# A change to a kernel

A Trainium2 kernel in raw Bass. Each change is traced through the code before it is run; then its result is given, and at the end why.

## The inputs

From the reference program:

~~~python
kernel_name = 'mk_seq_postln_d1_jaxref_r4_b8af93'
~~~

The reference program's inputs, by name, type and shape:

~~~text
L0_attn_x: float32 [16, 512, 256]
L0_attn_Wqkv: float32 [256, 768]
L0_attn_bqkv: float32 [768]
L0_attn_Wout: float32 [256, 256]
L0_attn_bout: float32 [256]
L0_attn_Wgate: float32 [256, 256]
L0_attn_bgate: float32 [256]
L0_attn_pos_bias: float32 [40, 16]
L0_ffn_rw1: float32 [256, 1024]
L0_ffn_rb1: float32 [1024]
L0_ffn_rw2: float32 [1024, 8]
L0_ffn_rb2: float32 [8]
L0_ffn_ew1: float32 [8, 256, 1024]
L0_ffn_eb1: float32 [8, 1024]
L0_ffn_ew2: float32 [8, 1024, 256]
L0_ffn_eb2: float32 [8, 256]
~~~

## The kernel

This version passes the check below. Parts that the changes do not touch are left out, as marked.

~~~python
import concourse.bass as bass
from concourse import mybir
from contextlib import ExitStack
FP32 = mybir.dt.float32
F16 = mybir.dt.float16
U32 = mybir.dt.uint32
I32 = mybir.dt.int32
ALU = mybir.AluOpType
ACT = mybir.ActivationFunctionType
AX = mybir.AxisListType
P = 128
B, N, D, H = 16, 512, 256, 16
HD = D // H
TILES = N // P
# ... lines 15 to 19 left out
E, CAP, FF = 8, 1024, 1024
HT = FF // P
TOK = B * N
SLOTS = E * CAP
LN_EPS = 1e-5
# ... lines 25 to 27 left out
DROPPED = 65536.0
PAIRS = H // 2
STACK = 64
MROW = 3 * HD
KST = MROW + 1
VW = 2 * HD + 1
COL = {0: 0, 1: 512, 3: 896, 2: 1024}
# ... lines 35 to 60 stand in the diff
        self.eng, self.passed = eng, passed
    def wait_ge(self, sem, value):
        self.eng.wait_ge(sem, value)
# ... lines 64 to 82 stand in the diff
    if not isinstance(value, int) or value > 0:
        eng.wait_ge(sem, value)
def iterations():
    return range(-2, B + 2)
def gp_table():
    table = {}
    count = [0] * GP_BANKS
    for it in iterations():
        u = 0
        for slot in range(H):
            for stage, part in SLOTS_OF[slot]:
                for k in range(UNITS.get((stage, part), 0)):
                    if 0 <= it + AHEAD[stage] < B:
                        table[it, stage, part, k] = (u % GP_BANKS, count[u % GP_BANKS])
                        count[u % GP_BANKS] += 1
# ... lines 98 to 104 stand in the diff
        return GP[n.c - AHEAD[stage], stage, part, k]
    bank, before = GP[FIRST_LOOP, stage, part, k]
    it = n.shift(-AHEAD[stage])
    return bank, it.at(GP_PER, before - FIRST_LOOP * GP_PER)
def run_iterations(eng, name, head, part, tail=None):
    plan = [[] for _ in range(H)]
    for slot in range(H):
        for stage, p in SLOTS_OF[slot]:
            if stage in part:
                at = slot + (0 if name == "pe" else LATER.get((name, stage, p), 1))
                plan[at % H].append((at // H, stage, p))
    def one(it):
        for k in range(H):
            head(it, k)
            for late, stage, p in plan[k]:
                n = it.shift(AHEAD[stage] - late)
                if n.in_range():
                    part[stage](n, p)
            if tail:
                tail(it, k)
    for c in range(-2, FIRST_LOOP):
        one(Batch(None, c))
    with eng.Fori(FIRST_LOOP // 2, (LAST_LOOP + 1) // 2) as i:
        one(Batch(i, 0))
        one(Batch(i, 1))
    for c in range(LAST_LOOP + 1, B + 2):
        one(Batch(None, c))
# ... lines 132 to 134 left out
def build(nc, x, Wqkv, bqkv, Wout, bout, Wgate, bgate, pos_bias,
# ... lines 136 to 147 left out
    eo = dram("eo", (SLOTS, D), FP32)
    outer = ExitStack()
    with outer:
# ... lines 151 to 153 left out
        gslot = keep("gslot", [P, TOK // P * 2], U32)
# ... lines 155 to 158 left out
def attention(nc, g):
    ctx = ExitStack()
    with ctx:
        def sb(name, shape, dt):
            return ctx.enter_context(nc.sbuf_tensor(name, shape, dt))
        def pb(name, shape, dt):
            return ctx.enter_context(nc.psum_tensor(name, shape, dt))
        def sem(name):
            return ctx.enter_context(nc.semaphore(name))
        ident, gslot, gweight = g["ident"], g["gslot"], g["gweight"]
# ... lines 169 to 191 left out
        taken = sb("taken", [P, E], FP32)
        xin = sb("xin", [P, TILES, D], FP32)
        x16 = sb("x16", [P, 2, TILES, D], F16)
# ... lines 195 to 213 left out
        stats = sb("stats", [P, TILES, 6], FP32)
        mv = sb("mv", [P, TILES, 2], FP32)
        veps = sb("veps", [P, TILES], FP32)
        halfneg = sb("halfneg", [P, TILES], FP32)
        rstd = sb("rstd", [P, TILES], FP32)
# ... lines 219 to 228 left out
        rpos = sb("rpos", [P, TILES, E], FP32)
        rover = sb("rover", [P, TILES, E], FP32)
        rprod = sb("rprod", [P, TILES, 2, E], FP32)
        rslot = sb("rslot", [P, TILES, 2], FP32)
        sidx = sb("sidx", [P, TILES, 2], U32)
        rkeep = sb("rkeep", [P, TILES, 2], FP32)
        rdiff = sb("rdiff", [P, TILES], FP32)
        rexp = sb("rexp", [P, TILES], FP32)
        rprob = sb("rprob", [P, TILES, 2], FP32)
# ... lines 238 to 243 left out
        xh_ready, xl_ready = sem("xh_ready"), sem("xl_ready")
# ... lines 245 to 255 left out
        o_drained = sem("o_drained")
        og_step, og_ready, og_hi, og_lo = sem("og_step"), sem("og_ready"), sem("og_hi"), sem("og_lo")
        nmr_ready = sem("nmr_ready")
        xres_ready, ln_step, var_ready, veps_ready = sem("xres_ready"), sem("ln_step"), sem("var_ready"), sem("veps_ready")
# ... lines 260 to 266 stand in the diff
            bank, before = gp_slot(n, stage, part, k)
            eng.wait_ge(gp_full[bank], before + 1)
            return gp[bank]
        def drained(eng, n, stage, part, k):
            bank, before = gp_slot(n, stage, part, k)
            eng.wait_ge(gp_drained[bank], before + 1)
        def gp_done(instruction, n, stage, part, k):
            instruction.then_inc(gp_drained[gp_slot(n, stage, part, k)[0]], 1)
        def feat_used_by_proj(eng, n):
            ahead = n.shift(2)
            full(eng, ahead if ahead.in_range() else Batch(None, B - 1), "proj", "vg1", 1)
        def feat_used_before_proj(eng, n):
            if n.i is not None or n.c >= 3:
                full(eng, n.shift(-3), "rout", "h3", 1)
            elif n.c >= 1:
                full(eng, n.shift(-1), "proj", "vg1", 1)
        def split_done(eng, n, h):
            mine = [g for g in range(H) if (g in POOL_HEADS) == (h in POOL_HEADS)]
            eng.wait_ge(plo_pool if h in POOL_HEADS else plo_dve, n.at(len(mine), mine.index(h) + 1))
        def split_weights(eng, engine, n, h):
            eng.wait_ge(exp_ready, n.at(H, h + 1))
            engine.tensor_tensor(p16[:, h % 2, 1, :], sc[:, h % 2, :], p16[:, h % 2, 0, :],
                                 ALU.subtract).then_inc(plo_pool if h in POOL_HEADS else plo_dve, 1)
# ... lines 290 to 294 left out
        def _(sync):
            sp = Apart(sync, sp_passed)
            def load_x(n):
                wait(sp, xh_ready, n.at(1))
                wait(sp, xl_ready, n.at(1))
                sync.dma_start(xin[:, :, :], g["x_rows"][bass.ds(n.at(N), N), :].rearrange("(t p) d -> p t d", p=P)).then_inc(x_loaded, 16)
            def head(n, h):
# ... lines 302 to 305 left out
                if h == 9:
                    if n.i is not None or n.c > 0:
                        drained(sp, n.shift(-1), "outp", "w", 1)
                    sync.dma_start(xres[:, :, :], g["x_rows"][bass.ds(n.at(N), N), :].rearrange("(t p) d -> p t d", p=P)).then_inc(xres_loaded, 16)
            def proj(n, part):
# ... lines 311 to 314 left out
                if w == 0:
                    wait(sp, stack_in[n.par], n.half(192))
# ... lines 317 to 331 left out
            def maxp(n, part):
# ... lines 333 to 335 left out
                sync.dma_start(m_dram[n.par], mT[:, :]).then_inc(m_stored, 16)
                sp.wait_ge(m_stored, n.at(16, 16))
                for e in range(2):
                    r = STACK * e + MROW
                    sync.dma_start(qs[n.par][r:r + 1, :, :], m_dram[n.par][PAIRS * e:PAIRS * (e + 1), :].unsqueeze(0)).then_inc(m_in[n.par], 16)
            def outp(n, part):
                if part == "y":
                    sp.wait_ge(y_ready, n.at(4, 4))
                    sync.dma_start(xln[bass.ds(n.at(N), N), :].rearrange("(t p) d -> p t d", p=P), y32[:, :, :]).then_inc(y_stored, 16)
# ... lines 345 to 347 left out
            sp.wait_ge(y_stored, 16 * B)
        @block.tensor
        def _(pe):
            def unit(n, stage, part, k):
                bank, before = gp_slot(n, stage, part, k)
                wait(pe, gp_drained[bank], before)
                return gp[bank], gp_full[bank]
            def transposes(n, stage, part, k, src):
                bank, is_full = unit(n, stage, part, k)
                view = bank[:, :].bitcast(F16)
                for c in range(CT):
                    for t in range(TILES):
                        last = nc.tensor.transpose(view[:, c * N + t * P:c * N + (t + 1) * P], src(t, c), ident[:, :])
                last.then_inc(is_full, 1)
# ... lines 362 to 366 left out
            def scores(n, h):
                p, e = h // 2, h % 2
                rows = slice(STACK * e, STACK * e + KST)
                if h == 0:
                    pe.wait_ge(m_in[n.par], n.half(32, 32))
                for k, js in enumerate(((0,), (1, 3), (2,))):
                    bank, before = st_slot(n, h, k)
                    wait(pe, st_drained[bank], before)
# ... lines 375 to 380 left out
            def values(n, h):
# ... lines 382 to 384 left out
                if h % 2 == 0:
                    wait(pe, o_drained, n.at(PAIRS, h // 2))
                for i in range(TILES):
                    for j in range(i + 1):
                        c = COL[j] + P * (i - j)
                        nc.tensor.matmul(opv[:, h % 2, i, :], p16[:, h % 2, 0, c:c + P], vs[n.par][:, j, h, :],
                                         start=(j == 0), stop=False, skip_group_check=True)
                        last = nc.tensor.matmul(opv[:, h % 2, i, 0:HD + 1], p16[:, h % 2, 1, c:c + P], vs[n.par][:, j, h, 0:HD + 1],
                                                start=False, stop=(j == i), skip_group_check=True)
                last.then_inc(pv_done, 1)
            def head(it, k):
# ... lines 396 to 411 stand in the diff
                              bank[:, :]).then_inc(is_full, 1)
                else:
                    for t in range(2 * int(part[2]), 2 * int(part[2]) + 2):
                        bank, is_full = unit(n, "proj", part, t % 2)
                        last = terms(lambda a, c: featT[:, a, c, P * t:P * (t + 1)], lambda b, c: wvg[:, b, c, :], bank[:, :])
                        last.then_inc(is_full, 1)
            def maxp(n, part):
                if part == "t":
                    bank, is_full = unit(n, "maxp", "t", 0)
                    drained(pe, n, "maxp", "far3", 0)
# ... lines 422 to 428 left out
                if part == "near0":
                    pe.wait_ge(stack_in[n.par], n.half(192, 192))
# ... lines 431 to 459 left out
            def outp(n, part):
# ... lines 461 to 465 left out
                elif part == "w":
                    drained(pe, n, "outp", "t", 0)
                    drained(pe, n, "outp", "t", 1)
# ... lines 469 to 474 left out
            def rout(n, part):
# ... lines 476 to 480 left out
                else:
                    if part == "h0":
                        drained(pe, n, "rout", "t", 0)
                        drained(pe, n, "rout", "t", 1)
# ... lines 485 to 489 left out
            def rank(n, part):
                if part == "l":
                    bank, is_full = unit(n, "rank", "l", 0)
                    pe.wait_ge(hid_lo, n.at(HT, HT))
                    for t in range(TILES):
                        for ht in range(HT):
                            nc.tensor.matmul(bank[:, 16 * t:16 * t + 16], hid16[:, 0, ht, P * t:P * (t + 1)], wr2[:, ht, :],
                                             start=(ht == 0), stop=False, skip_group_check=True)
                            last = nc.tensor.matmul(bank[:, 16 * t:16 * t + E], hid16[:, 1, ht, P * t:P * (t + 1)], wr2[:, ht, 0:E],
                                                    start=False, stop=(ht == HT - 1), skip_group_check=True)
                    last.then_inc(is_full, 1)
                elif part == "c":
                    bank, is_full = unit(n, "rank", "c", 0)
                    pe.wait_ge(chosen_ready, n.at(1, 1))
                    for t in range(TILES):
                        for s in range(t + 1):
                            nc.tensor.matmul(bank[:, E * t:E * (t + 1)], (before_mat if s == t else ones_mat)[:, :], chosen[:, s, :],
                                             start=(s == 0), stop=(s == t))
                    for s in range(TILES):
# ... lines 509 to 515 stand in the diff
                act.wait_ge(pv_done, n.at(H, h + 1))
                if h == 1:
                    wait(act, og_step, n.at(4, -1))
                nc.scalar.copy(ob[:, :, h - 1:h + 1, :].rearrange("q i h c -> q h i c"), opv[:, :, :, :]).then_inc(o_drained, 1)
            def weights(n, h):
                bank, before = st_slot(n, h, 2)
                act.wait_ge(st_drained[bank], before + 1)
                wait(act, pv_done, n.at(H, h - 1))
                nc.scalar.activation(p16[:, h % 2, 0, :], sc[:, h % 2, :], ACT.Exp)
                nc.scalar.activation(sc[:, h % 2, :], sc[:, h % 2, :], ACT.Exp).then_inc(exp_ready, 1)
            def tail(it, k):
                if head_at(it, k):
                    weights(*head_at(it, k))
                if k % 2 == 1 and head_at(it, k - 2):
                    evacuate_values(*head_at(it, k - 2))
            def transposed(n, stage, used):
                for i in range(2):
                    bank = full(act, n, stage, PART_OF_T[stage], i)
# ... lines 534 to 552 stand in the diff
                        gp_done(nc.scalar.activation(rows32[:, u, :], bank[:, :], ACT.Identity, bias=bqk[:, u:u + 1], scale=scale),
                                n, "proj", part, u % 2)
                else:
                    for t in range(2 * int(part[2]), 2 * int(part[2]) + 2):
                        drained(act, n, "proj", part, t % 2)
                        if t == 0:
                            wait(act, og_ready, n.at(1, -1))
                        nc.scalar.activation(eg[n.par][:, H * t:H * (t + 1), :].rearrange("q h d -> q (h d)"), vg32[:, t % 2, D:2 * D],
                                             ACT.Exp, scale=-1.0).then_inc(eg_ready, 1)
            def gate(n, part):
                if part == "mul":
                    act.wait_ge(og_ready, n.at(1, 1))
                    nc.scalar.copy(og16[:, 0, :, :].rearrange("q t d -> q (t d)"), og[:, :, :].rearrange("q a d -> q (a d)")).then_inc(og_hi, 1)
            def outp(n, part):
                if part == "t":
                    transposed(n, "outp", lambda: feat_used_by_proj(act, n))
                elif part == "y":
                    act.wait_ge(nmr_ready, n.at(1, 1))
                    wait(act, scattered, n.at(128))
                    for t in range(TILES):
                        nc.scalar.activation(y32[:, t, :], y32[:, t, :], ACT.Identity, bias=nmr[:, t:t + 1], scale=rstd[:, t:t + 1]).then_inc(y_ready, 1)
                    act.wait_ge(y_ready, n.at(4, 4))
                    nc.scalar.copy(y16[:, :, 0:D], y32[:, :, :]).then_inc(yh_ready, 1)
            def rout(n, part):
                if part == "t":
                    transposed(n, "rout", lambda: full(act, n, "outp", "w", 1))
                else:
                    for k in range(2):
                        ht = 2 * int(part[1]) + k
                        bank = full(act, n, "rout", part, k)
                        wait(act, hid_lo, n.at(HT, ht - 3))
                        if ht == 0:
                            act.wait_ge(qk_split, n.at(4, 12) if n.i is not None else min(n.at(4, 12), 4 * B))
                        if ht == 0 and (n.i is not None or n.c > 0):
                            full(act, n.shift(-1), "rank", "l", 0)
                        nc.scalar.activation(hid16[:, 0, ht, :], bank[:, :], ACT.Relu, bias=br1[:, ht:ht + 1], scale=1.0 / WS)
                        gp_done(nc.scalar.activation(rows32[:, ht % 4, :], bank[:, :], ACT.Relu, bias=br1[:, ht:ht + 1], scale=1.0 / WS),
                                n, "rout", part, k)
            def rank(n, part):
# ... lines 592 to 598 stand in the diff
            def biases(n, h):
                p, e = h // 2, h % 2
                if head_at(n, h - 2):
                    split_done(dve, *head_at(n, h - 2))
                for k, js in enumerate(((0,), (1, 3), (2,))):
# ... lines 604 to 610 left out
            def head(it, k):
# ... lines 612 to 615 left out
            def proj(n, part):
                if part[:2] == "vg":
                    for t in range(2 * int(part[2]), 2 * int(part[2]) + 2):
                        bank = full(dve, n, "proj", part, t % 2)
                        wait(dve, v_split, n.at(4, t - 1))
                        wait(dve, eg_ready, n.at(4, t - 1))
                        gp_done(nc.vector.scalar_tensor_tensor(vg32[:, t % 2, :], bank[:, :], 1.0 / WS, bvg[:, :], ALU.mult, ALU.add),
                                n, "proj", part, t % 2)
            def gate(n, part):
# ... lines 625 to 627 left out
                if part[:3] == "sum":
                    if half == 0:
                        wait(dve, og_lo, n.at(1))
# ... lines 631 to 636 left out
                    last.then_inc(og_step, 1)
                elif part[:3] == "inv":
                    dve.wait_ge(og_step, n.at(4, 2 * half + 1))
                    v = oden[:, :, :].rearrange("q (i h) d -> q i (h d)", h=H)[:, :, PAIRS * HD * half:PAIRS * HD * (half + 1)]
                    nc.vector.reciprocal(v, v).then_inc(og_step, 1)
                else:
                    dve.wait_ge(og_step, n.at(4, 4))
                    nc.vector.tensor_tensor(og[:, :, :], og[:, :, :], oden[:, :, :], ALU.mult).then_inc(og_ready, 1)
            def maxp(n, part):
                if part == "t":
                    bank = full(dve, n, "maxp", "t", 0)
                    wait(dve, m_stored, n.at(16))
# ... lines 649 to 664 left out
            def outp(n, part):
                if part == "w":
                    wait(dve, y_stored, n.at(16))
                    wait(dve, yh_ready, n.at(1))
# ... lines 669 to 673 left out
                    for u in range(2):
                        drained(dve, n, "outp", "w", u)
                    for t in range(TILES):
                        nc.vector.bn_stats(stats[:, t, :], y32[:, t, :]).then_inc(ln_step, 1)
                    alone.wait_ge(ln_step, n.at(TILES, TILES))
                    for t in range(TILES):
                        nc.vector.bn_aggr(mv[:, t, :], stats[:, t, :]).then_inc(var_ready, 1)
                elif part == "y":
                    dve.wait_ge(yh_ready, n.at(1, 1))
                    nc.vector.tensor_tensor(y16[:, :, D:2 * D], y32[:, :, :], y16[:, :, 0:D], ALU.subtract).then_inc(yl_ready, 1)
            def rout(n, part):
                if part[0] == "h":
                    for k in range(2):
                        ht = 2 * int(part[1]) + k
# ... lines 688 to 694 stand in the diff
                if part == "l":
                    bank = full(dve, n, "rank", "l", 0)
                    pairs = bank[:, 0:16 * TILES].rearrange("q (t k e) -> q t k e", t=TILES, k=2)
                    step(1, nc.vector.scalar_tensor_tensor(lg[:, :, :], pairs[:, :, 1, :], 1.0 / WS, br2[:, :, :], ALU.mult, ALU.add))
                    gp_done(nc.vector.scalar_tensor_tensor(lg[:, :, :], pairs[:, :, 0, :], 1.0 / WS, lg[:, :, :], ALU.mult, ALU.add), n, "rank", "l", 0)
                    drained(alone, n, "rank", "l", 0)
# ... lines 701 to 706 left out
                    step(4, nc.vector.tensor_copy(topf[:, :, :], topi[:, :, 0:2]))
                    step(5, nc.vector.tensor_tensor(onehot[:, :, :, :], expert_id[:, :].unsqueeze(1).unsqueeze(1).to_broadcast([P, TILES, 2, E]),
                                                    topf[:, :, :].unsqueeze(3).to_broadcast([P, TILES, 2, E]), ALU.is_equal))
                    nc.vector.tensor_tensor(chosen[:, :, :], onehot[:, :, 0, :], onehot[:, :, 1, :], ALU.add).then_inc(chosen_ready, 1)
# ... lines 711 to 720 stand in the diff
                    step(11, nc.vector.tensor_reduce(rslot[:, :, :], rprod[:, :, :, :], AX.X, ALU.add))
                    wait(dve, scattered, n.at(128))
# ... lines 723 to 733 stand in the diff
            rprob_ready = sem("rprob_ready")
            run_iterations(dve, "dve", head, dict(proj=proj, maxp=maxp, gate0=gate, gate=gate, outp=outp, rout=rout, rank=rank))
        @block.gpsimd
        def _(gpsimd):
            pool = Apart(gpsimd, pool_passed)
            def proj(n, part):
                if part[:2] == "qk":
                    for u in range(2 * int(part[2]), 2 * int(part[2]) + 2):
                        drained(pool, n, "proj", part, u % 2)
                        nc.gpsimd.tensor_tensor(qk16[:, 1, u, :], rows32[:, u, :], qk16[:, 0, u, :], ALU.subtract).then_inc(qk_split, 1)
                elif part[:2] == "vg":
                    wait(pool, pv_done, n.at(H, -H))
                    for t in range(2 * int(part[2]), 2 * int(part[2]) + 2):
                        drained(pool, n, "proj", part, t % 2)
                        v = vg32[:, t % 2, 0:D].rearrange("q (h d) -> q h d", h=H)
                        nc.gpsimd.tensor_copy(vs[n.par][:, t, :, 0:HD], v).then_inc(v_hi, 1)
                        pool.wait_ge(v_hi, n.at(4, t + 1))
                        nc.gpsimd.tensor_tensor(vs[n.par][:, t, :, HD + 1:VW], v, vs[n.par][:, t, :, 0:HD], ALU.subtract).then_inc(v_split, 1)
            def outp(n, part):
                if part == "t":
                    pool.wait_ge(xres_loaded, n.at(16, 16))
                    nc.gpsimd.tensor_tensor(xres[:, :, :], xres[:, :, :], g_bo, ALU.add).then_inc(xres_ready, 1)
                elif part == "w":
                    pool.wait_ge(var_ready, n.at(TILES, TILES))
                    nc.gpsimd.tensor_scalar(veps[:, :], mv[:, :, 1], LN_EPS, 0.0, ALU.add, ALU.max)
                    nc.gpsimd.tensor_scalar(nmr[:, :], mv[:, :, 0], -1.0, 0.0, ALU.mult, ALU.add).then_inc(veps_ready, 1)
                    pool.wait_ge(veps_ready, n.at(1, 1))
                    nc.gpsimd.tensor_tensor(rstd[:, :], veps[:, :], halfneg[:, :], ALU.pow).then_inc(rstd_ready, 1)
                    pool.wait_ge(rstd_ready, n.at(1, 1))
                    nc.gpsimd.tensor_tensor(nmr[:, :], nmr[:, :], rstd[:, :], ALU.mult).then_inc(nmr_ready, 1)
            def split(n, part):
                pool.wait_ge(xh_ready, n.at(1, 1))
                nc.gpsimd.tensor_tensor(x16[:, 1, :, :], xin[:, :, :], x16[:, 0, :, :], ALU.subtract).then_inc(xl_ready, 1)
            def rank(n, part):
                if part[0] == "s":
# ... lines 769 to 773 left out
                    for k in range(2):
                        nc.gpsimd.indirect_dma_start(
                            out=disp[:, :], out_offset=bass.IndirectOffsetOnAxis(ap=sidx[:, t, k:k + 1], axis=0),
                            in_=y16[:, t, :], in_offset=None, bounds_check=SLOTS - 1, oob_is_err=False).then_inc(scattered, 16)
            def gate(n, part):
# ... lines 779 to 782 left out
            def head(it, k):
# ... lines 784 to 787 left out
            pool.wait_ge(scattered, 128 * B)
def setup(nc, g, a):
    with ExitStack() as ctx:
        def sem(name):
            return ctx.enter_context(nc.semaphore(name))
# ... lines 793 to 811 left out
        loaded, tables_in, stored = sem("setup_loaded"), sem("setup_tables"), sem("setup_stored")
# ... lines 813 to 910 left out
def experts(nc, g):
# ... lines 912 to 914 left out
    with ExitStack() as ctx:
        def sb(name, shape, dt):
            return ctx.enter_context(nc.sbuf_tensor(name, shape, dt))
        def sem(name):
            return ctx.enter_context(nc.semaphore(name))
        ident, disp, eo = g["ident"], g["disp"], g["eo"]
# ... lines 921 to 960 left out
        with nc.Block() as block:
            @block.sync
            def _(sp):
# ... lines 964 to 972 left out
                def store(e, gr):
                    sp.wait_ge(dn_drained, e.at(4, 2 * gr + 2))
                    sp.dma_start(eo[bass.ds(e.at(CAP, gr * ROWS), ROWS), :].rearrange("(t p) d -> p t d", p=P), y[:, gr, :, :]).then_inc(y_out[gr], 16)
# ... lines 976 to 981 left out
                def step(e, gr):
                    if exists(e.shift(1)):
                        (load_w1 if gr == 0 else load_w2)(e.shift(1))
                        load_rows(e.shift(1), gr)
                    if exists(prev(e, gr)[0]):
                        store(*prev(e, gr))
# ... lines 988 to 993 left out
                def transposes(e, gr):
                    pe.wait_ge(rows_in[gr], e.at(16, 16))
                    for i in range(2):
                        wait(pe, tr_drained[i], e.at(2, gr))
                        view = tr[i][:, :].bitcast(F16)
                        for c in range(CT):
                            for t in range(RT):
                                last = nc.tensor.transpose(view[:, c * ROWS + t * P:c * ROWS + (t + 1) * P],
                                                           rows[:, gr, t, D * i + P * c:D * i + P * (c + 1)], ident[:, :])
                        last.then_inc(tr_full[i], 1)
# ... lines 1004 to 1031 left out
                def step(e, gr):
                    up_product(e, gr)
                    if exists(nxt(e, gr)[0]):
                        transposes(*nxt(e, gr))
                    if exists(prev(e, gr)[0]):
                        down_product(*prev(e, gr))
# ... lines 1038 to 1044 left out
            def _(act):
                alone = Apart(act, act_passed)
                def split_w1(e):
                    act.wait_ge(w1_in, e.at(16, 16))
                    wait(act, up_full, e.at(16, -16))
                    nc.scalar.activation(w1[e.par][:, 0, :, :], w1s[:, :, :], ACT.Copy, scale=WS).then_inc(w1_hi, 1)
                def split_w2(e):
                    act.wait_ge(w2_in, e.at(16, 16))
                    wait(act, dn_full, e.at(4, -4))
                    nc.scalar.activation(w2[e.par][:, 0, :, :], w2s[:, :, :], ACT.Copy, scale=WS).then_inc(w2_hi, 1)
# ... lines 1055 to 1058 left out
                def step(e, gr):
                    for h in range(HT):
                        alone.wait_ge(up_full, e.at(16, 8 * gr + h + 1))
                        wait(alone, h_lo, e.at(16, 8 * gr + h - 1))
                        nc.scalar.activation(h32[:, h % 2, :], up[h % 4][:, :], ACT.Relu, bias=g_b1(e, h), scale=1.0 / WS).then_inc(up_drained, 1)
                    if exists(nxt(e, gr)[0]):
                        row_evacuation(act, nc.scalar.copy, 1, *nxt(e, gr))
                    if exists(e.shift(1)):
                        (split_w1 if gr == 0 else split_w2)(e.shift(1))
# ... lines 1068 to 1071 left out
            def _(dve):
                def split_w1(e):
                    dve.wait_ge(w1_hi, e.at(1, 1))
                    nc.vector.scalar_tensor_tensor(w1[e.par][:, 1, :, :], w1s[:, :, :], WS, w1[e.par][:, 0, :, :], ALU.mult, ALU.subtract).then_inc(w1_lo, 1)
                def split_w2(e):
                    dve.wait_ge(w2_hi, e.at(1, 1))
                    nc.vector.scalar_tensor_tensor(w2[e.par][:, 1, :, :], w2s[:, :, :], WS, w2[e.par][:, 0, :, :], ALU.mult, ALU.subtract).then_inc(w2_lo, 1)
                def down_evacuation(e, gr):
                    for u in range(2):
                        dve.wait_ge(dn_full, e.at(4, 2 * gr + u + 1))
                        wait(dve, y_out[gr], e.at(16))
                        nc.vector.scalar_tensor_tensor(y[:, gr, 2 * u:2 * u + 2, :], dn[u][:, :].rearrange("p (t d) -> p t d", t=2), 1.0 / WS,
                                                       b2[:, bass.ds(e.at(1), 1), :].to_broadcast([P, 2, D]), ALU.mult, ALU.add).then_inc(dn_drained, 1)
# ... lines 1085 to 1088 left out
                def step(e, gr):
                    for h in range(HT):
                        dve.wait_ge(h_hi, e.at(16, 8 * gr + h + 1))
                        nc.vector.tensor_tensor(h16[:, gr, 1, h, :], h32[:, h % 2, :], h16[:, gr, 0, h, :], ALU.subtract).then_inc(h_lo, 1)
                    if exists(nxt(e, gr)[0]):
                        row_evacuation(dve, nc.vector.tensor_copy, 0, *nxt(e, gr))
                    if exists(e.shift(1)):
                        (split_w1 if gr == 0 else split_w2)(e.shift(1))
                    if exists(prev(e, gr)[0]):
                        down_evacuation(*prev(e, gr))
                run(dve, step)
                down_evacuation(Batch(None, E - 1), 1)
            @block.gpsimd
            def _(gpsimd):
                pool = Apart(gpsimd, pool_passed)
                def step(e, gr):
                    wait(pool, dn_full, e.at(4, 2 * gr - 2))
                    for h in range(HT):
                        pool.wait_ge(up_drained, e.at(16, 8 * gr + h + 1))
# ... lines 1108 to 1113 stand in the diff
        def sem(name):
# ... lines 1115 to 1156 stand in the diff
                nc.gpsimd.memset(halfneg[:, :], -0.5).then_inc(half_ready, 1)
                pool.wait_ge(half_ready, 1)
# ... lines 1159 to 1178 stand in the diff
                def normalise(n):
                    dve.wait_ge(c_rstd, n.at(1, 1))
# ... lines 1181 to 1187 stand in the diff
                    dve.wait_ge(got_in[n.par], n.half(16 * K2, 16 * K2))
                    for k in range(2):
                        for t in range(TILES):
                            if k:
                                dve.wait_ge(added, n.at(K2, t + 1))
                            nc.vector.scalar_tensor_tensor(res[:, n.par, t, :], got[:, n.par, 2 * t + k, :], wt[:, n.par, 2 * t + k:2 * t + k + 1],
                                                           res[:, n.par, t, :], ALU.mult, ALU.add).then_inc(added, 1)
                    for t in range(TILES):
                        dve.wait_ge(added, n.at(K2, TILES + t + 1))
                        nc.vector.bn_stats(stats[:, n.par, t, :], res[:, n.par, t, :]).then_inc(c_stats, 1)
# ... lines 1198 to 1207 stand in the diff
def kernel(**inputs):
    import numpy as _np
    import concourse.bacc as _bacc
    from concourse import mybir as _mybir
# ... lines 1212 to 1222 left out
~~~

## The check

Each version is built for the chip and then run in the instruction-level simulator with its race detector on. The run must end, and the outputs must be finite and agree with the reference within bounds. A version can fail by a data race, a semaphore race, a deadlock, NaN or inf, wrong values, a read of memory that it has not written, or a refusal by the build. The simulator fills memory that was never written with NaN and refuses most reads of bytes that still belong to an earlier tile.

## Change 1, to the kernel above

~~~diff
--- before.py
+++ after.py
@@ -35,26 +35,25 @@
 SCW = 1280
 GP_BANKS, ST_BANKS = 3, 4
 SLOTS_OF = {
-    0: [("gate", "inv0"), ("proj", "x")], 1: [("proj", "qk0"), ("gate", "sum1")],
-    2: [("rank", "l"), ("proj", "qk1"), ("gate", "inv1")],
-    3: [("proj", "vg0"), ("gate", "mul")], 4: [("proj", "vg1"), ("rank", "c")],
-    5: [("rank", "s0"), ("rank", "s1")], 6: [("outp", "t"), ("maxp", "near0"), ("maxp", "near1"), ("rank", "s2")],
-    7: [("outp", "w"), ("rank", "s3")], 8: [("maxp", "near2"), ("maxp", "near3")],
-    9: [("maxp", "far0"), ("maxp", "far1"), ("outp", "y")], 10: [("maxp", "far2"), ("gate0", "sum0")],
-    11: [("maxp", "far3"), ("rout", "t")], 12: [("maxp", "t"), ("rout", "h0")],
-    13: [("rout", "h1"), ("split", "x")], 14: [("rout", "h2")], 15: [("rout", "h3")],
+    0: [("proj", "qk0")], 1: [("proj", "qk1"), ("gate", "sum1")], 2: [("proj", "vg0"), ("gate", "inv1")],
+    3: [("rank", "l"), ("proj", "vg1"), ("gate", "mul")], 4: [], 5: [("maxp", "near0"), ("rank", "c")],
+    6: [("outp", "t"), ("maxp", "near1"), ("rank", "s0"), ("rank", "s1")],
+    7: [("outp", "w"), ("rank", "s2"), ("rank", "s3")], 8: [("maxp", "near2")],
+    9: [("maxp", "near3"), ("maxp", "far0"), ("outp", "y")], 10: [("maxp", "far1"), ("maxp", "far2"), ("gate0", "sum0")],
+    11: [("maxp", "far3"), ("rout", "t")], 12: [("maxp", "t"), ("rout", "h0"), ("gate0", "inv0"), ("split", "x")],
+    13: [("rout", "h1")], 14: [("rout", "h2")], 15: [("rout", "h3"), ("feat", "x")],
 }
-AHEAD = {"split": 2, "proj": 1, "maxp": 1, "gate0": 0, "gate": -1, "outp": -1, "rout": -1, "rank": -2}
+AHEAD = {"split": 2, "feat": 2, "proj": 1, "maxp": 1, "gate0": 0, "gate": -1, "outp": -1, "rout": -1, "rank": -2}
 LATER = {("act", "proj", "vg0"): 2, ("act", "proj", "vg1"): 2, ("act", "gate", "mul"): 2, ("act", "rank", "l"): 3,
          ("pool", "proj", "vg0"): 2, ("pool", "proj", "vg1"): 2, ("pool", "gate", "mul"): 2,
          ("dve", "rout", "h0"): 2, ("dve", "rout", "h1"): 2, ("dve", "rout", "h2"): 2, ("dve", "rout", "h3"): 2}
-UNITS = {("proj", "x"): 2, ("proj", "qk0"): 2, ("proj", "qk1"): 2, ("proj", "vg0"): 2, ("proj", "vg1"): 2,
+UNITS = {("feat", "x"): 2, ("proj", "qk0"): 2, ("proj", "qk1"): 2, ("proj", "vg0"): 2, ("proj", "vg1"): 2,
          ("outp", "t"): 2, ("outp", "w"): 2, ("maxp", "near0"): 2, ("maxp", "near1"): 2, ("maxp", "near2"): 2,
          ("maxp", "near3"): 2, ("maxp", "far0"): 1, ("maxp", "far1"): 1, ("maxp", "far2"): 1, ("maxp", "far3"): 1,
          ("maxp", "t"): 1,
          ("rout", "t"): 2, ("rout", "h0"): 2, ("rout", "h1"): 2, ("rout", "h2"): 2, ("rout", "h3"): 2,
          ("rank", "l"): 1, ("rank", "c"): 1}
-POOL_HEADS = (0, 2, 3, 7, 8, 9, 12, 13)
+POOL_HEADS = (2, 3, 5, 7, 9, 10, 12, 14)
 FIRST_LOOP, LAST_LOOP = 2, 13
 class Apart:
     def __init__(self, eng, passed):
@@ -64,19 +63,19 @@
         if not isinstance(value, int):
             self.eng.sem_inc(self.passed, 1)
 class Batch:
-    def __init__(self, i, c):
-        self.i, self.c = i, c
+    def __init__(self, i, c, width=2):
+        self.i, self.c, self.width = i, c, width
     def at(self, k, plus=0):
         v = k * self.c + plus
-        return v if self.i is None else self.i * (2 * k) + v
+        return v if self.i is None else self.i * (self.width * k) + v
     def half(self, k, plus=0):
-        v = k * (self.c // 2) + plus
+        v = k * (self.c // self.width) + plus
         return v if self.i is None else self.i * k + v
     @property
     def par(self):
-        return self.c % 2
+        return self.c % self.width
     def shift(self, d):
-        return Batch(self.i, self.c + d)
+        return Batch(self.i, self.c + d, self.width)
     def in_range(self):
         return self.i is not None or 0 <= self.c < B
 def wait(eng, sem, value):
@@ -98,7 +97,7 @@
                     u += 1
     return table
 GP = gp_table()
-GP_PER = (GP[3, "proj", "x", 0][1] - GP[2, "proj", "x", 0][1])
+GP_PER = (GP[3, "feat", "x", 0][1] - GP[2, "feat", "x", 0][1])
 assert sum(UNITS.values()) == GP_PER * GP_BANKS
 def gp_slot(n, stage, part, k):
     if n.i is None:
@@ -260,7 +259,7 @@
         rstd_ready, y_ready = sem("rstd_ready"), sem("y_ready")
         yh_ready, yl_ready, y_stored = sem("yh_ready"), sem("yl_ready"), sem("y_stored")
         hid_lo = sem("hid_lo")
-        r_step, chosen_ready = sem("r_step"), sem("chosen_ready")
+        r_step, w_step, chosen_ready = sem("r_step"), sem("w_step"), sem("chosen_ready")
         diff_ready, rexp_ready, sidx_ready = sem("diff_ready"), sem("rexp_ready"), sem("sidx_ready")
         scattered = sem("scattered")
         def full(eng, n, stage, part, k):
@@ -396,16 +395,16 @@
                 for what, at in ((values, k - 2), (scores, k + 1)):
                     if head_at(it, at):
                         what(*head_at(it, at))
+            def feat(n, part):
+                pe.wait_ge(xh_ready, n.at(1, 1))
+                transposes(n, "feat", "x", 0, lambda t, c: x16[:, 0, t, P * c:P * (c + 1)])
+                pe.wait_ge(xl_ready, n.at(1, 1))
+                transposes(n, "feat", "x", 1, lambda t, c: x16[:, 1, t, P * c:P * (c + 1)])
             def proj(n, part):
-                if part == "x":
-                    pe.wait_ge(xh_ready, n.at(1, 1))
-                    transposes(n, "proj", "x", 0, lambda t, c: x16[:, 0, t, P * c:P * (c + 1)])
-                    pe.wait_ge(xl_ready, n.at(1, 1))
-                    transposes(n, "proj", "x", 1, lambda t, c: x16[:, 1, t, P * c:P * (c + 1)])
-                elif part[:2] == "qk":
+                if part[:2] == "qk":
                     if part == "qk0":
-                        drained(pe, n, "proj", "x", 0)
-                        drained(pe, n, "proj", "x", 1)
+                        drained(pe, n, "feat", "x", 0)
+                        drained(pe, n, "feat", "x", 1)
                     for u in range(2 * int(part[2]), 2 * int(part[2]) + 2):
                         bank, is_full = unit(n, "proj", part, u % 2)
                         terms(lambda a, c: wqk[:, a, c, P * u:P * (u + 1)], lambda b, c: featT[:, b, c, :],
@@ -509,7 +508,7 @@
                         last = nc.tensor.matmul(bank[:, E * TILES:E * (TILES + 1)], ones_mat[:, :], chosen[:, s, :],
                                                 start=(s == 0), stop=(s == TILES - 1))
                     last.then_inc(is_full, 1)
-            run_iterations(pe, "pe", head, dict(proj=proj, maxp=maxp, outp=outp, rout=rout, rank=rank))
+            run_iterations(pe, "pe", head, dict(feat=feat, proj=proj, maxp=maxp, outp=outp, rout=rout, rank=rank))
         @block.scalar
         def _(act):
             def evacuate_values(n, h):
@@ -534,19 +533,19 @@
                     if i == 0:
                         used()
                     gp_done(nc.scalar.copy(featT[:, i, :, :].rearrange("f c t -> f (c t)"), bank[:, :].bitcast(F16)), n, stage, PART_OF_T[stage], i)
-            PART_OF_T = {"proj": "x", "outp": "t", "rout": "t"}
+            PART_OF_T = {"feat": "x", "outp": "t", "rout": "t"}
             def split(n, part):
                 act.wait_ge(x_loaded, n.at(16, 16))
                 nc.scalar.copy(x16[:, 0, :, :], xin[:, :, :]).then_inc(xh_ready, 1)
+            def feat(n, part):
+                transposed(n, "feat", lambda: feat_used_before_proj(act, n))
             def proj(n, part):
-                if part == "x":
-                    transposed(n, "proj", lambda: feat_used_before_proj(act, n))
-                elif part[:2] == "qk":
+                if part[:2] == "qk":
                     for u in range(2 * int(part[2]), 2 * int(part[2]) + 2):
                         bank = full(act, n, "proj", part, u % 2)
+                        if n.i is not None or n.c >= 3:
+                            act.wait_ge(hid_lo, n.at(HT, u + 5 - 3 * HT))
                         if u == 0:
-                            if n.i is not None or n.c >= 3:
-                                act.wait_ge(hid_lo, n.at(HT, -2 * HT))
                             wait(act, qk_stored, n.at(64))
                         scale = HD ** -0.5 / WS if u < 2 else 1.0 / WS
                         nc.scalar.activation(qk16[:, 0, u, :], bank[:, :], ACT.Identity, bias=bqk[:, u:u + 1], scale=scale)
@@ -592,7 +591,7 @@
                 if part == "l":
                     act.wait_ge(diff_ready, n.at(1, 1))
                     nc.scalar.activation(rexp[:, :], rdiff[:, :], ACT.Exp).then_inc(rexp_ready, 1)
-            run_iterations(act, "act", lambda it, k: None, dict(split=split, proj=proj, gate=gate, outp=outp, rout=rout, rank=rank), tail)
+            run_iterations(act, "act", lambda it, k: None, dict(split=split, feat=feat, proj=proj, gate=gate, outp=outp, rout=rout, rank=rank), tail)
         @block.vector
         def _(dve):
             alone = Apart(dve, dve_passed)
@@ -688,7 +687,7 @@
                         drained(dve, n, "rout", part, k)
                         nc.vector.tensor_tensor(hid16[:, 1, ht, :], rows32[:, ht % 4, :], hid16[:, 0, ht, :], ALU.subtract).then_inc(hid_lo, 1)
             def rank(n, part):
-                RS = 13
+                RS = 12
                 def step(k, instruction):
                     instruction.then_inc(r_step, 1)
                     (alone if k == 2 else dve).wait_ge(r_step, n.at(RS, k))
@@ -711,10 +710,18 @@
                     nc.vector.tensor_tensor(rdiff[:, :], top[:, :, 1], top[:, :, 0], ALU.subtract).then_inc(diff_ready, 1)
                 elif part == "c":
                     bank = full(dve, n, "rank", "c", 0)
-                    step(6, nc.vector.tensor_tensor(rpos[:, :, :], bank[:, 0:E * TILES].rearrange("q (t e) -> q t e", t=TILES),
-                                                    taken[:, :].unsqueeze(1).to_broadcast([P, TILES, E]), ALU.add))
+                    dve.wait_ge(rexp_ready, n.at(1, 1))
+                    nc.vector.tensor_scalar(rdiff[:, :], rexp[:, :], 1.0, None, ALU.add).then_inc(w_step, 1)
+                    nc.vector.tensor_tensor(rpos[:, :, :], bank[:, 0:E * TILES].rearrange("q (t e) -> q t e", t=TILES),
+                                            taken[:, :].unsqueeze(1).to_broadcast([P, TILES, E]), ALU.add).then_inc(r_step, 1)
+                    dve.wait_ge(w_step, n.at(2, 1))
+                    nc.vector.reciprocal(rprob[:, :, 0], rdiff[:, :]).then_inc(w_step, 1)
+                    dve.wait_ge(r_step, n.at(RS, 6))
+                    nc.vector.tensor_scalar(rover[:, :, :], rpos[:, :, :], float(CAP), DROPPED, ALU.is_ge, ALU.mult).then_inc(r_step, 1)
                     gp_done(nc.vector.tensor_tensor(taken[:, :], bank[:, E * TILES:E * (TILES + 1)], taken[:, :], ALU.add), n, "rank", "c", 0)
-                    step(7, nc.vector.tensor_scalar(rover[:, :, :], rpos[:, :, :], float(CAP), DROPPED, ALU.is_ge, ALU.mult))
+                    dve.wait_ge(w_step, n.at(2, 2))
+                    nc.vector.tensor_tensor(rprob[:, :, 1], rexp[:, :], rprob[:, :, 0], ALU.mult).then_inc(rprob_ready, 1)
+                    dve.wait_ge(r_step, n.at(RS, 7))
                     step(8, nc.vector.tensor_tensor(rpos[:, :, :], rpos[:, :, :], rover[:, :, :], ALU.add))
                     step(9, nc.vector.tensor_tensor(rpos[:, :, :], rpos[:, :, :], expert_row[:, :, :], ALU.add))
                     step(10, nc.vector.tensor_tensor(rprod[:, :, :, :], onehot[:, :, :, :], rpos[:, :, :].unsqueeze(2).to_broadcast([P, TILES, 2, E]), ALU.mult))
@@ -723,11 +730,8 @@
                     nc.vector.tensor_copy(sidx[:, :, :], rslot[:, :, :]).then_inc(sidx_ready, 1)
                     nc.vector.tensor_scalar(gslot[:, bass.ds(n.at(2 * TILES), 2 * TILES)], rslot[:, :, :].rearrange("q t k -> q (t k)"),
                                             float(SLOTS - 1), None, ALU.min)
-                    nc.vector.tensor_scalar(rkeep[:, :, :], rslot[:, :, :], float(SLOTS), None, ALU.is_lt)
-                    dve.wait_ge(rexp_ready, n.at(1, 1))
-                    step(12, nc.vector.tensor_scalar(rdiff[:, :], rexp[:, :], 1.0, None, ALU.add))
-                    step(13, nc.vector.reciprocal(rprob[:, :, 0], rdiff[:, :]))
-                    nc.vector.tensor_tensor(rprob[:, :, 1], rexp[:, :], rprob[:, :, 0], ALU.mult).then_inc(rprob_ready, 1)
+                    nc.vector.tensor_scalar(rkeep[:, :, :], rslot[:, :, :], float(SLOTS), None, ALU.is_lt).then_inc(r_step, 1)
+                    dve.wait_ge(r_step, n.at(RS, 12))
                     dve.wait_ge(rprob_ready, n.at(1, 1))
                     nc.vector.tensor_tensor(gweight[:, bass.ds(n.at(2 * TILES), 2 * TILES)], rprob[:, :, :].rearrange("q t k -> q (t k)"),
                                             rkeep[:, :, :].rearrange("q t k -> q (t k)"), ALU.mult)
@@ -1108,6 +1112,7 @@
                         nc.gpsimd.tensor_copy(h16[:, gr, 0, h, :], h32[:, h % 2, :]).then_inc(h_hi, 1)
                 run(gpsimd, step)
 def combine(nc, g):
+    BUFS = 4
     with ExitStack() as ctx:
         def sb(name, shape, dt):
             return ctx.enter_context(nc.sbuf_tensor(name, shape, dt))
@@ -1115,42 +1120,47 @@
             return ctx.enter_context(nc.semaphore(name))
         gslot, gweight, xln, eo = g["gslot"], g["gweight"], g["xln"], g["eo"]
         K2 = 2 * TILES
-        idx, wt = sb("idx", [P, 2, K2], U32), sb("wt", [P, 2, K2], FP32)
-        res = sb("res", [P, 2, TILES, D], FP32)
-        got = sb("got", [P, 2, K2, D], FP32)
-        stats, mv = sb("stats2", [P, 2, TILES, 6], FP32), sb("mv2", [P, 2, TILES, 2], FP32)
-        veps, halfneg, rstd = sb("veps2", [P, TILES], FP32), sb("halfneg2", [P, TILES], FP32), sb("rstd2", [P, 2, TILES], FP32)
-        res_in = [sem(f"res_in{i}") for i in range(2)]
-        got_in = [sem(f"got_in{i}") for i in range(2)]
+        idx, wt = sb("idx", [P, BUFS, K2], U32), sb("wt", [P, BUFS, K2], FP32)
+        res = sb("res", [P, BUFS, TILES, D], FP32)
+        got = sb("got", [P, BUFS, K2, D], FP32)
+        stats, mv = sb("stats2", [P, BUFS, TILES, 6], FP32), sb("mv2", [P, BUFS, TILES, 2], FP32)
+        veps, halfneg = sb("veps2", [P, BUFS, TILES], FP32), sb("halfneg2", [P, TILES], FP32)
+        rstd = sb("rstd2", [P, BUFS, TILES], FP32)
+        res_in = [sem(f"res_in{i}") for i in range(BUFS)]
+        got_in = [sem(f"got_in{i}") for i in range(BUFS)]
+        stored = [sem(f"stored{i}") for i in range(BUFS)]
         idx_ready, half_ready = sem("idx_ready"), sem("half_ready")
         dve_passed, pool_passed = sem("combine_dve_passed"), sem("combine_pool_passed")
         wt_ready, added, c_stats, c_var, c_veps, c_rstd, c_done = (sem(s) for s in ("wt_ready", "added", "c_stats", "c_var", "c_veps", "c_rstd", "c_done"))
-        stored = [sem(f"stored{i}") for i in range(2)]
         def run(eng, step):
-            for c in range(2):
-                step(Batch(None, c))
-            with eng.Fori(1, B // 2 - 1) as i:
-                step(Batch(i, 0))
-                step(Batch(i, 1))
-            for c in range(B - 2, B):
-                step(Batch(None, c))
+            for c in range(BUFS):
+                step(Batch(None, c, BUFS))
+            with eng.Fori(1, B // BUFS - 1) as i:
+                for c in range(BUFS):
+                    step(Batch(i, c, BUFS))
+            for c in range(B - BUFS, B + 2):
+                step(Batch(None, c, BUFS))
         def rows_of(t, n):
             return t[bass.ds(n.at(N), N), :].rearrange("(t p) d -> p t d", p=P)
         with nc.Block() as block:
             @block.sync
             def _(sp):
-                def step(n):
+                def load(n):
                     wait(sp, stored[n.par], n.half(16))
                     sp.dma_start(res[:, n.par, :, :], rows_of(xln, n)).then_inc(res_in[n.par], 16)
-                    if n.i is not None or n.c >= 1:
-                        store(n.shift(-1))
                 def store(n):
                     sp.wait_ge(c_done, n.at(TILES, TILES))
                     sp.dma_start(rows_of(g["out_rows"], n), res[:, n.par, :, :]).then_inc(stored[n.par], 16)
+                def step(n):
+                    if n.shift(-2).in_range():
+                        store(n.shift(-2))
+                    if n.i is not None or n.c + 2 < B:
+                        load(n.shift(2))
+                for c in range(2):
+                    load(Batch(None, c, BUFS))
                 run(sp, step)
-                store(Batch(None, B - 1))
-                for i in range(2):
-                    sp.wait_ge(stored[i], 16 * (B // 2))
+                for i in range(BUFS):
+                    sp.wait_ge(stored[i], 16 * (B // BUFS))
             @block.gpsimd
             def _(gpsimd):
                 pool = Apart(gpsimd, pool_passed)
@@ -1159,20 +1169,20 @@
                 def inverse_deviation(n):
                     wait(pool, c_rstd, n.at(1))
                     pool.wait_ge(c_var, n.at(TILES, TILES))
-                    nc.gpsimd.tensor_scalar(veps[:, :], mv[:, n.par, :, 1], LN_EPS, 0.0, ALU.add, ALU.max).then_inc(c_veps, 1)
+                    nc.gpsimd.tensor_scalar(veps[:, n.par, :], mv[:, n.par, :, 1], LN_EPS, 0.0, ALU.add, ALU.max).then_inc(c_veps, 1)
                     pool.wait_ge(c_veps, n.at(1, 1))
-                    nc.gpsimd.tensor_tensor(rstd[:, n.par, :], veps[:, :], halfneg[:, :], ALU.pow).then_inc(c_rstd, 1)
+                    nc.gpsimd.tensor_tensor(rstd[:, n.par, :], veps[:, n.par, :], halfneg[:, :], ALU.pow).then_inc(c_rstd, 1)
                 def step(n):
-                    wait(pool, added, n.at(K2, -K2))
-                    nc.gpsimd.tensor_copy(idx[:, n.par, :], gslot[:, bass.ds(n.at(K2), K2)]).then_inc(idx_ready, 1)
-                    pool.wait_ge(idx_ready, n.at(1, 1))
-                    for k in range(K2):
-                        nc.gpsimd.indirect_dma_start(out=got[:, n.par, k, :], out_offset=None, in_=eo[:, :],
-                                                     in_offset=bass.IndirectOffsetOnAxis(ap=idx[:, n.par, k:k + 1], axis=0)).then_inc(got_in[n.par], 16)
-                    if n.i is not None or n.c >= 1:
-                        inverse_deviation(n.shift(-1))
+                    if n.in_range():
+                        wait(pool, added, n.at(K2, -(BUFS - 1) * K2))
+                        nc.gpsimd.tensor_copy(idx[:, n.par, :], gslot[:, bass.ds(n.at(K2), K2)]).then_inc(idx_ready, 1)
+                        pool.wait_ge(idx_ready, n.at(1, 1))
+                        for k in range(K2):
+                            nc.gpsimd.indirect_dma_start(out=got[:, n.par, k, :], out_offset=None, in_=eo[:, :],
+                                                         in_offset=bass.IndirectOffsetOnAxis(ap=idx[:, n.par, k:k + 1], axis=0)).then_inc(got_in[n.par], 16)
+                    if n.shift(-2).in_range():
+                        inverse_deviation(n.shift(-2))
                 run(gpsimd, step)
-                inverse_deviation(Batch(None, B - 1))
             @block.vector
             def _(dve):
                 alone = Apart(dve, dve_passed)
@@ -1181,7 +1191,7 @@
                     for t in range(TILES):
                         nc.vector.tensor_scalar(res[:, n.par, t, :], res[:, n.par, t, :], mv[:, n.par, t, 0:1], rstd[:, n.par, t:t + 1],
                                                 ALU.subtract, ALU.mult).then_inc(c_done, 1)
-                def step(n):
+                def add(n):
                     nc.vector.tensor_copy(wt[:, n.par, :], gweight[:, bass.ds(n.at(K2), K2)]).then_inc(wt_ready, 1)
                     dve.wait_ge(wt_ready, n.at(1, 1))
                     dve.wait_ge(res_in[n.par], n.half(16, 16))
@@ -1198,10 +1208,12 @@
                     alone.wait_ge(c_stats, n.at(TILES, TILES))
                     for t in range(TILES):
                         nc.vector.bn_aggr(mv[:, n.par, t, :], stats[:, n.par, t, :]).then_inc(c_var, 1)
-                    if n.i is not None or n.c >= 1:
-                        normalise(n.shift(-1))
+                def step(n):
+                    if n.in_range():
+                        add(n)
+                    if n.shift(-2).in_range():
+                        normalise(n.shift(-2))
                 run(dve, step)
-                normalise(Batch(None, B - 1))
 _INS = ["x", "Wqkv", "bqkv", "Wout", "bout", "Wgate", "bgate", "pos_bias"]
 _FFN = ["rw1", "rb1", "rw2", "rb2", "ew1", "eb1", "ew2", "eb2"]
 _NAMES = [f"L0_attn_{n}" for n in _INS] + [f"L0_ffn_{n}" for n in _FFN]
~~~

### Trace

1. The diff in order.
   - `SLOTS_OF`, `AHEAD`, `UNITS`: the input transposes become stage `feat` (slot 15, ahead 2). proj parts move to slots 0-3, `rank l` to 3, `split` to 12, and `inv0` moves to `gate0` at slot 12. Touches the three gp banks, featT, x16, vg32, eg, oden.
   - `POOL_HEADS`: a different set of eight heads; plo_pool, plo_dve.
   - `Batch`: a `width` field, default 2.
   - `GP_PER`: keyed on `feat`.
   - Semaphore `w_step` added; `RS` 13 to 12.
   - PE and ACT: `feat` functions, and a per-u `hid_lo` wait before rows32 and qk16 writes.
   - DVE `rank c`: reordered; rdiff, rprob, rover, taken, rkeep.
   - `combine`: four buffers, distance 2; idx, wt, res, got, stats2, mv2, veps2, rstd2, res_in, got_in, stored.

2. gp bank counts. UNITS sums: feat 2, proj 8, outp 4, near 8, far 4, maxp t 1, rout 10, rank 2, giving 39 = 13 * 3. From it 2 slot 15 to it 3 slot 15 every stage is in range (rank has n = 1), so `GP_PER` is 13. The assertion holds. A late `feat` at it=2 has n=3, whose table row is it=1. The formula gives 13 + before - 26, and it=2 adds 13 per bank, so it agrees.

3. featT. PE does feat(n) at it = n-2, slot 15. ACT evacuates it one slot later, at it = n-1, slot 0, after `rout h3`. Could it overwrite features still being read? The last reader is rout(n-3) h3 at it = n-2, and `full(eng, n.shift(-3), "rout", "h3", 1)` covers it. For n = 1, 2 the proj branch covers proj(n-1). PE `qk0` waits on both feat drains. Closed.

4. PE at slot 15: feat unit 1 takes the bank of h3 unit 0, three units back. ACT drains that at slot 0 of the next iteration, needing `hid_lo` at 8n+3, from DVE h1 at slot 15. PE issued values(13) and the next scores in its head, before the plan. The printed lines show no cycle there; the DVE head is left out.

5. x16: ACT's `split` for batch it+2 runs at slot 13. The previous batch's PE transposes were already consumed by ACT's `feat` at slot 0, through `full`. Closed. rows32: ACT qk(n) part u waits for `hid_lo` 8(n-3)+u+5, which is the subtract of ht = 4+u of batch n-3, the last reader of rows32[u]. Closed.

6. Gate order. og_step increments per batch were sum0, inv0, sum1, inv1. Now sum0 falls on DVE slot 11 and inv0 on slot 13 of it=n, then sum1 on slot 2 and inv1 on slot 3 of it=n+1. The order is the same, so thresholds 1, 3, 4 still mean the same thing.

7. The vg parts and `gate mul`. `LATER` names ("act","gate","mul") and ("pool","gate","mul") but nothing for DVE, so DVE uses +1. `SLOTS_OF[3]` is `[("rank", "l"), ("proj", "vg1"), ("gate", "mul")]`, and `plan[at % H].append` keeps that order. DVE slot 3: vg0, inv1. DVE slot 4: rank l, vg1, mul. In the earlier version vg0 and mul were at slot 4 and vg1 at slot 5, so mul came before vg1. Does anything in vg1 depend on mul?

8. DVE vg1, t=2, has `wait(dve, eg_ready, n.at(4, t - 1))`, so eg_ready >= 4n+1. The only printed increment is in ACT proj, one per t; 4n+1 is met by batch n, t=0. Before that ACT runs `if t == 0: wait(act, og_ready, n.at(1, -1))`, so og_ready >= n-1. The increment of og_ready is the DVE tensor_tensor of `mul`, one per batch; the value n-1 needs batch n-2.

9. By hand:
   - it=-1, n=0: threshold -1, `wait` skips it. eg_ready reaches 4.
   - it=0, n=1: threshold 0, skipped. eg_ready reaches 8. No gate batch yet, since it-1 = -1.
   - it=1, n=2: ACT vg0 falls on slot 4 (2+2), t=0, and waits og_ready >= 1. That is mul of batch 0, with gate n = it-1 = 0, on DVE at it=1 slot 4. DVE reaches vg1(2) first: t=2 waits eg_ready >= 9. The count is 8.
   ACT stands at og_ready >= 1 before its ninth increment; DVE stands at eg_ready >= 9 before its first og_ready increment.

10. Can either side pass another way? Each engine's stream is in program order, and a blocked wait stops what follows. ACT's other eg_ready increments (t=1, 2, 3) come after t=0. DVE's mul is the only og_ready increment printed, and batch 0 has no earlier one. The in_range filter drops neither item: proj n=2 and gate n=0 are both in range. The wait for t=2 protects vg32[:, 0], which ACT reads at t=0, so the threshold really is batch n's. The cycle is closed on every schedule.

11. `rank c`, first run at it=2. The w_step waits 2n+1 and 2n+2 match two increments per batch. r_step: rpos gives 6, rover 7, then 8 to 11 by `step`, rkeep 12; RS = 12 agrees. rexp is ready from ACT slot 6 (3+3) and DVE runs `c` at slot 6; ACT's need there, diff_ready, comes from DVE slot 4. No cycle.

12. `combine`. Load(n) waits stored[par] >= 16*(n//4); for n=4 that is 16, from store(0), issued just before on the same queue after c_done 4. Gather(4) waits added >= 32-24 = 8, batch 0 finished. In the loop i=1, c=0, shift(-2) gives par 2 and batch 2. Loads reach 15 at c=13; the tail c=16, 17 does only store, deviation and normalise of 14 and 15. The final stored value is 64. res plus got take 48 KiB per partition. Closed.

13. Weighing. The combine and rank rewrites hold on the printed lines. The schedule move puts DVE vg1 ahead of the mul that ACT's vg0 needs, a certain two-engine cycle at it=1, before `rank` or `combine` ever run. The forecast is a deadlock between ACT (og_ready >= 1) and DVE (eg_ready >= 9).

Verdict before the run: it deadlocks (chance of passing: 3 in 100).

### Result

The version deadlocked.

~~~text
DeadlockException: Deadlock detected!
simulate(): machine quiescent with 26 timeline(s) still parked — deadlock:
  core 0 I-10012: parked on SemWait { wait: SyncWait { sync_type: semaphore, id: 137, ant_name: Some("eg_ready"), wait_mode: sem_ge_imm, wait_value: Some(9), wait_reg: None }, receive_overhead_ns: 7 }
  core 0 I-11861: parked on SemWait { wait: SyncWait { sync_type: semaphore, id: 121, ant_name: Some("gp_drained1"), wait_mode: sem_ge_imm, wait_value: Some(22), wait_reg: None }, receive_overhead_ns: 35 }
[cut]
~~~

## Trying a fix

Step 9 found it: `eg_ready` 9 is DVE `vg1` at t=2 of batch 2, queued before `mul` of batch 0. By the table, `gp_drained1` 22 needs that same vg1's drain. In slot 3 `mul` must precede `vg1`, which keeps both buffer guards intact.

~~~diff
--- before.py
+++ after.py
@@ -37,5 +37,5 @@
 SLOTS_OF = {
     0: [("proj", "qk0")], 1: [("proj", "qk1"), ("gate", "sum1")], 2: [("proj", "vg0"), ("gate", "inv1")],
-    3: [("rank", "l"), ("proj", "vg1"), ("gate", "mul")], 4: [], 5: [("maxp", "near0"), ("rank", "c")],
+    3: [("rank", "l"), ("gate", "mul"), ("proj", "vg1")], 4: [], 5: [("maxp", "near0"), ("rank", "c")],
     6: [("outp", "t"), ("maxp", "near1"), ("rank", "s0"), ("rank", "s1")],
     7: [("outp", "w"), ("rank", "s2"), ("rank", "s3")], 8: [("maxp", "near2")],
~~~

DVE slot 4 becomes rank l, mul, vg1. Its `mul` needs only inv1 from slot 3, so ACT's vg0 gets `og_ready` and raises `eg_ready` to 9 and 10 for vg1. `mul` takes no bank, so the 39 units and their order stand. On ACT and Pool, `mul` now precedes vg1 at slot 5, without a printed cycle. The left-out heads and a race in the rewritten `combine`, which never ran, remain the risks. Chance of passing: 82 in 100.

The patched version passed the check.

The run confirms that listing `mul` before `vg1` in `SLOTS_OF[3]` closes the cycle, and it shows no further fault behind it; the patched version was not run on a chip. It cures the fault: both waits keep their thresholds. It gives up having vg1 issued ahead of `mul` on DVE, ACT and Pool; every part stays in the slot that the change gave it. The single hunk was the only one tried.

## Why change 1 failed

The deciding rule: each engine takes its stream in program order, and two engines deadlock when each waits for an increment that the other has queued behind its own wait. Before the change DVE ran `mul` at slot 4 and vg1 at slot 5, so the same waits were harmless.

The Trainium skill calls the ScalarE and VectorE queues strict FIFO and lists unsatisfiable semaphore waits as a cause of hangs, so a chip would hang too (not run).

The trace in hindsight. The verdict was right, for the right cause. Steps 7 to 9 decided it: the DVE slot 4 order, then the two thresholds against the counts. Recounted and agreeing: 39 units over three banks, `RS` 12, final `stored` 64, and 48 KiB for `res` plus `got`. Step 4 stayed open on the left-out DVE head, and step 11 did not see `step` 3, which is left out. The pass of the patched version, with only the order in slot 3 changed, settles both for the simulator, along with the `rank c` and `combine` rewrites. The trace did not predict the parked `gp_drained1` wait; the try derived it from the bank table.

To carry over. When a schedule table changes the order of stages on any engine, take each wait on another engine and check that the increment it leads back to is not now queued behind that wait. Start at the first batch whose threshold is above zero, then check the later batches as well.
